# A change to a kernel

A Trainium2 kernel in raw Bass. Each change is traced through the code before it is run; then its result is given, and at the end why.

## The inputs

From the reference program:

~~~python
kernel_name = 'mk_seq_postln_d2_jaxref_r8_0f54eb'
~~~

The reference program's inputs, by name, type and shape:

~~~text
L0_attn_x: float32 [1, 2048, 128]
L0_attn_W_dkv: float32 [128, 32]
L0_attn_W_uk: float32 [32, 512]
L0_attn_W_uv: float32 [32, 512]
L0_attn_W_dq: float32 [128, 64]
L0_attn_W_uq: float32 [64, 512]
L0_attn_W_qr: float32 [64, 256]
L0_attn_W_kr: float32 [128, 32]
L0_attn_W_out: float32 [512, 128]
L0_attn_idx_wq: float32 [128, 256]
L0_attn_idx_wk: float32 [128, 64]
L0_attn_idx_w: float32 [4]
L0_attn_raw_delta: float32 [16]
L0_ffn_w_router: float32 [128, 32]
L0_ffn_w_gate: float32 [32, 128, 128]
L0_ffn_w_up: float32 [32, 128, 128]
L0_ffn_w_down: float32 [32, 128, 128]
L1_attn_gate_W: float32 [1152, 128]
L1_attn_value_W: float32 [128, 128]
L1_attn_gamma: float32 [128]
L1_attn_beta: float32 [128]
L1_ffn_Wg: float32 [8, 128]
L1_ffn_W1: float32 [8, 128, 88]
L1_ffn_W3: float32 [8, 128, 88]
L1_ffn_W2: float32 [8, 88, 128]
L1_ffn_Ws1: float32 [128, 176]
L1_ffn_Ws3: float32 [128, 176]
L1_ffn_Ws2: float32 [176, 128]
~~~

## The kernel

This version passes the check below. Parts that the changes do not touch are left out, as marked.

~~~python
from contextlib import ExitStack
import numpy as np
import concourse.bass as bass
from concourse import mybir
F32 = mybir.dt.float32
U32 = mybir.dt.uint32
ALU = mybir.AluOpType
ACT = mybir.ActivationFunctionType
P = 128
L = 2048
D = 128
NT = L // P
# ... lines 13 to 38 left out
E1, H1 = 8, 88
NHC = E1 + 2
CH = 512
NCH = L // CH
TPC = CH // P
# ... lines 44 to 154 left out
def program(nc, dram, out):
    with ExitStack() as ctx:
        def sb(name, shape, dt=F32):
            return ctx.enter_context(nc.sbuf_tensor(name, shape, dt))
# ... lines 159 to 202 left out
        QF = sb("QF", [P, NH, P])
# ... lines 204 to 208 left out
        S = sb("S", [P, 2, NS])
# ... lines 210 to 244 left out
        w_up = xT[:, 0:2 * NHC * H1].rearrange("p (a e n) -> p a e n", a=2, e=NHC)
        w_down = cq_region[0:H1, 0:NHC * D].rearrange("p (e n) -> p e n", e=NHC)
        gamma = cq_region[:, NHC * D:(NHC + 1) * D]
        beta = cq_region[:, (NHC + 1) * D:(NHC + 2) * D]
        w_g8 = cq_region[:, (NHC + 2) * D:(NHC + 2) * D + E1]
# ... lines 250 to 256 left out
        names = """ld_cst ld_x ld_w ld_raw ld_late zeroed z_ready zslots kv_mm
# ... lines 258 to 260 left out
            y_mm y_add bn ln_a x1_n x1d x1_t x1_cp lg_mm lg_e rt_a rt cum_mm lg_cp rte plc slots_ready ld_l1""".split()
# ... lines 262 to 276 left out
        with nc.Block() as block:
            @block.sync
            def _(sp):
# ... lines 280 to 326 left out
                sp.dma_start(w_up[:, 0, 0:E1, :], dram["W1"]).then_inc(s["ld_l1"], 16)
                sp.dma_start(w_up[:, 1, 0:E1, :], dram["W3"]).then_inc(s["ld_l1"], 16)
                sp.dma_start(w_up[:, 0, E1:, :], dram["Ws1"]).then_inc(s["ld_l1"], 16)
                sp.dma_start(w_up[:, 1, E1:, :], dram["Ws3"]).then_inc(s["ld_l1"], 16)
# ... lines 331 to 333 left out
                sp.dma_start(w_down[:, 0:E1, :], dram["W2"]).then_inc(s["ld_l1"], 16)
                sp.dma_start(w_down[:, E1:, :], dram["Ws2"]).then_inc(s["ld_l1"], 16)
# ... lines 336 to 372 left out
            def _(pe):
# ... lines 374 to 495 left out
                def cumulate(t):
                    pe.wait_ge(s["rt"], 5 * t + 4)
# ... lines 498 to 541 left out
            def _(act):
                act.wait_ge(s["ld_raw"], 16)
                act.activation(dlt[:, 0, :], raw[:, :], ACT.Exp, scale=-1.0).then_inc(s["rope_a"], 1)
# ... lines 545 to 564 left out
                for h in range(2):
                    act.wait_ge(s["mu"], h + 1)
                    m = kmu[:, 8 * h:8 * h + 8, :]
                    act.activation(m, m, ACT.Exp).then_inc(s["key_l"], 1)
# ... lines 569 to 592 left out
                def q_softplus(t):
# ... lines 594 to 598 left out
                    act.activation(qe[:, :, :, :], qe[:, :, :, :], ACT.Exp).then_inc(s["q_e"], 1)
# ... lines 600 to 612 left out
                def exps(n):
# ... lines 614 to 618 left out
                    act.activation(PR[:, n % 4, 0:NS], S[:, n % 2, :], ACT.Exp, bias=nmin[:, n % 2:n % 2 + 1],
# ... lines 620 to 642 left out
                def norm_scale(t):
# ... lines 644 to 647 left out
                    act.activation(lnv[:, 1, 0:1], lnv[:, 0, 0:1], ACT.Exp, scale=-0.5).then_inc(s["ln_a"], 1)
# ... lines 649 to 653 left out
                def gate_exp(t):
                    act.wait_ge(s["rt"], 5 * t + 1)
                    act.activation(rex[:, :], rlog[:, :], ACT.Exp, bias=rsm[:, 0:1],
# ... lines 657 to 693 left out
            def _(dve):
# ... lines 695 to 702 left out
                link(dve.tensor_scalar(dlt[:, 2, :], dlt[:, 1, :], float(-2 * np.pi), float(np.pi),
# ... lines 704 to 848 left out
                def route(t):
# ... lines 850 to 856 left out
                    dve.tensor_scalar(rsm[:, 0:1], r8[:, 0:1], -1.0, None, ALU.mult).then_inc(s["rt"], 1)
                    dve.max_index(out=r8i[:, :], in_max=r8[:, :], in_values=rlog[:, :]).then_inc(s["rt"], 1)
                    dve.wait_ge(s["rt"], 5 * t + 2)
                    dve.tensor_copy(rsm[:, 2:3], r8i[:, 0:1]).then_inc(s["rt"], 1)
                    dve.wait_ge(s["rt"], 5 * t + 3)
                    dve.tensor_scalar(onehot[:, :], cst[:, C_IOTA:C_IOTA + E0], rsm[:, 2:3], None,
                                      ALU.is_equal).then_inc(s["rt"], 1)
                def place(t):
                    dve.wait_ge(s["cum_mm"], t + 1)
                    dve.tensor_tensor(ohsum[:, :], ohsum[:, :], onehot[:, :], ALU.add).then_inc(s["rt"], 1)
# ... lines 867 to 871 left out
                    dve.tensor_scalar(rsm[:, 4:5], rsm[:, 3:4], float(C0), None, ALU.is_le).then_inc(s["rt_a"], 1)
                    dve.reciprocal(rsm[:, 5:6], rsm[:, 1:2]).then_inc(s["rt_a"], 1)
                    dve.scalar_tensor_tensor(out=rsm[:, 6:7], in0=rsm[:, 2:3], scalar=float(C0), in1=rsm[:, 3:4],
# ... lines 875 to 879 left out
                    dve.tensor_scalar(slot_out[:, t:t + 1], rsm[:, 6:7], -1.0, float(NSLOT - 1), ALU.add,
# ... lines 881 to 885 left out
                    st, b = divmod(n, NB)
                    if 0 <= n + 1 < NT * NB:
                        g_rotate(n + 1)
                    if 0 <= n - 3 < NT * NB:
                        s_minimum(n - 3)
                    if 0 <= n - 5 < NT * NB:
                        row_inverse(n - 5)
                    if 0 <= st + 1 < NT:
                        if b == 1:
                            q_min(st + 1)
                        if b == 2:
                            q_rotate(st + 1, 0)
                        if b == 3:
                            q_rotate(st + 1, 1)
                    if 0 <= st - 2 < NT:
                        if b == 1:
                            add_and_stats(st - 2)
                        if b == 2:
                            normalize(st - 2)
                        if b == 5:
                            route(st - 2)
                        if b == 7:
                            place(st - 2)
                    for kind, t, i in index_steps.get(n, ()):
                        if kind == "sum":
                            combine(t, i)
                            if i == chunks_of(t) - 1:
                                index_mask(t)
                        else:
                            topk_step(t, i)
        flat = G[:, :, :, :].rearrange("p a g n -> p (a g n)")
        strips = {}
        for region, view, parts in (
                ("G", flat, (("x2", NT * D), ("x2T", L), ("vT", L + 2 * ROLL), ("acc", CH), ("tmp", CH), ("mvs", 64))),
                ("R", R[:, :, :, :].rearrange("p a h n -> p (a h n)"), (("yg", NT * D), ("sig", 4 * CH))),
                ("SC", SC[:, :, :].rearrange("p a n -> p (a n)"),
                 (("xb", NXB * EG * D), ("xbT", 2 * EG * C0), ("yb", 2 * EG * D))),
                ("Q", Q[:, :, :, :].rearrange("p a q h -> p (a q h)"), (("x3", 2 * CH), ("x3T", 2 * CH))),
                ("OT", ot_region[:, :], (("sl", 2 * CH), ("hd", 2 * CH))),
                ("OT, before", ot_region[:, :], (("hid", 2 * EG * C0), ("sil", 2 * EG * C0))),
                ("KT", KT[:, :, :, :].rearrange("p a g n -> p (a g n)"), (("n1", CH), ("s2", CH))),
                ("QF", QF[:, :, :].rearrange("p h n -> p (h n)"), (("accf", CH), ("res", CH))),
                ("PT", PT[:, :, :].rearrange("p a n -> p (a n)"), (("tmpP", CH),)),
                ("PR", PR[:, :, :].rearrange("p a n -> p (a n)"), (("accP", CH),))):
            at = 0
            for name, size in parts:
                strips[name] = view[:, at:at + size]
                at += size
            assert at <= view.shape[1], (region, at)
        second_part(nc, dram, out, ctx, sem, strips, dict(
            cst=cst, ident=ident, xr=xr, gm=gm, slot_out=slot_out, w_ex=w_ex, s_we=s_we, load_experts=load_experts,
            w_value=w_value, w_gates=w_gates, w_up=w_up, w_down=w_down, gamma=gamma, beta=beta, w_g8=w_g8,
            xslots=xslots, yslots=yslots, banks=[psK, psX, psI[0], psI[1], psS[0], psP, psS[1], psM]))
def second_part(nc, dram, out, ctx, sem, m, k):
    cst, ident, xr, gm, w_ex, s_we = k["cst"], k["ident"], k["xr"], k["gm"], k["w_ex"], k["s_we"]
    w_value, w_gates, w_up, w_down = k["w_value"], k["w_gates"], k["w_up"], k["w_down"]
    gamma, beta, w_g8 = k["gamma"], k["beta"], k["w_g8"]
    bank = k["banks"]
    GC = EG * C0
    xb = m["xb"].rearrange("p (a e n) -> p a e n", a=NXB, e=EG)
    yb = m["yb"].rearrange("p (a e n) -> p a e n", a=2, e=EG)
    xbT = m["xbT"].rearrange("p (a n) -> p a n", a=2)
    hid = m["hid"].rearrange("p (a n) -> p a n", a=2)
    sil = m["sil"].rearrange("p (a n) -> p a n", a=2)
    yg = m["yg"].rearrange("p (t n) -> p t n", t=NT)
    x2 = m["x2"].rearrange("p (t n) -> p t n", t=NT)
    x2T, vT = m["x2T"], m["vT"]
    sig = m["sig"].rearrange("p (a n) -> p a n", a=4)
    acc, tmp, accP, tmpP = m["acc"], m["tmp"], m["accP"], m["tmpP"]
    x3 = m["x3"].rearrange("p (a t n) -> p a t n", a=2, t=TPC)
    x3T = m["x3T"].rearrange("p (a n) -> p a n", a=2)
    sl = m["sl"].rearrange("p (a n) -> p a n", a=2)
    hd = m["hd"].rearrange("p (a n) -> p a n", a=2)
    n1 = m["n1"].rearrange("p (t n) -> p t n", t=TPC)
    s2 = m["s2"].rearrange("p (t n) -> p t n", t=TPC)
    accf = m["accf"].rearrange("p (t n) -> p t n", t=TPC)
    res = m["res"].rearrange("p (t n) -> p t n", t=TPC)
    def sb(name, shape, dt=F32):
        return ctx.enter_context(nc.sbuf_tensor(name, shape, dt))
    stt = sb("stt", [P, TPC, 6])
# ... lines 966 to 971 stand in the diff
    t8 = sb("t8", [P, TPC, 8])
    t8i = sb("t8i", [P, TPC, 8], U32)
    t8f = sb("t8f", [P, TPC, 8])
    oh = sb("oh", [P, 2, TPC, E1])
    wt = sb("wt", [P, 2, TPC, E1])
    den = sb("den", [P, 2, TPC])
    out_rows = out.rearrange("(c t p) d -> c p t d", t=TPC, p=P)
    names = """xbt xbt_cp gate up silu hid y_mm y_cp y_st z ln pool_r x2_n x2_t x2_cp v_mm v_cp wrap
        x2b gt_mm sig prod prodP acc_done o_t lnc lnp x3_t x3_cp lg_mm rt lexp wts h_mm g_mm sl hd root d_mm dacc fin st_out
        halfset""".split()
    s = {n: sem("t_" + n) for n in names}
    s_xb = [sem(f"t_xb{i}") for i in range(NXB)]
# ... lines 984 to 990 stand in the diff
    ORDER = (E1, E1 + 1) + tuple(range(E1))
    with nc.Block() as block:
        @block.sync
        def _(sp):
            def load_slots(g):
                if g >= NXB:
                    sp.wait_ge(s["xbt"], g - NXB + 1)
                sp.dma_start(xb[0:C0, g % NXB, :, :],
                             k["xslots"][GC * g:GC * (g + 1), :].rearrange("(e c) d -> c e d", c=C0)
                             ).then_inc(s_xb[g % NXB], 16)
            for g in range(NXB):
                load_slots(g)
            for g in range(NXB, NEG):
                load_slots(g)
                if g < NEG - 1:
                    sp.wait_ge(s["y_mm"], g - NXB + 1)
                    k["load_experts"](sp, g + 1)
            for c in range(NCH):
                sp.wait_ge(s["fin"], c + 1)
                sp.dma_start(out_rows[c], res).then_inc(s_out[c % 2], 16)
                sp.wait_ge(s_out[c % 2], 16 * (c // 2 + 1))
# ... lines 1012 to 1018 stand in the diff
                pool.indirect_dma_start(yg[:, t, :], None, k["yslots"],
                                        bass.IndirectOffsetOnAxis(ap=k["slot_out"][:, t:t + 1], axis=0)
                                        ).then_inc(s_yg[t // TPC], 16)
            done = [0]
            def root(n_stats):
                pool.wait_ge(s["ln"], n_stats)
                pool.tensor_scalar(rstd[:, :], mv[:, :, 1], LN_EPS, None, ALU.add).then_inc(s["pool_r"], 1)
                done[0] += 1
                pool.wait_ge(s["pool_r"], done[0])
                pool.tensor_tensor(rstd[:, :], rstd[:, :], half[:, :], ALU.pow).then_inc(s["pool_r"], 1)
                done[0] += 1
            pool.wait_ge(s["x2_t"], NCH)
            for c in range(NCH):
                pool.tensor_tensor(x2[:, TPC * c:TPC * (c + 1), :], x2[:, TPC * c:TPC * (c + 1), :],
                                   beta[:, None, :].to_broadcast([P, TPC, D]), ALU.add).then_inc(s["x2b"], 1)
            pool.wait_ge(s["wrap"], 2)
            seen = 8 * NCH
            for j in range(-1, NCH + 1):
                if j + 1 < NCH:
                    c = j + 1
                    for i, g in enumerate(POOL_GATES):
                        n = NGATE * c + g
                        base = (2 * NPG - 1) * c
                        v = vT[:, ROLL + SHIFTS[g] + CH * c:ROLL + SHIFTS[g] + CH * (c + 1)]
                        pool.wait_ge(s["sig"], n + 1)
                        if i == 0:
                            if c >= 1:
                                pool.wait_ge(s["acc_done"], c)
                            pool.tensor_tensor(accP, v, sig[:, n % 4, :], ALU.mult).then_inc(s["prodP"], 1)
                        else:
                            pool.wait_ge(s["prodP"], base + 2 * i - 1)
# ... lines 1050 to 1055 stand in the diff
                if j + 1 < NCH:
                    seen += 8
                    root(seen)
                    pool.wait_ge(s["lnc"], 8 * c + 4)
                    pool.tensor_tensor(n1, n1, gamma[:, None, :].to_broadcast([P, TPC, D]),
                                       ALU.mult).then_inc(s["lnp"], 1)
                    pool.wait_ge(s["lnp"], 2 * c + 1)
                    pool.tensor_tensor(s2, n1, x2[:, TPC * c:TPC * (c + 1), :], ALU.add).then_inc(s["lnp"], 1)
                    seen += 8
                    root(seen)
        @block.tensor
        def _(pe):
            gate_bank, up_bank = (bank[2], bank[6]), (bank[3], bank[7])
            def expert_transpose(g):
                pe.wait_ge(s_xb[g % NXB], 16 * (g // NXB + 1))
                if g >= 2:
                    pe.wait_ge(s["xbt_cp"], g - 1)
                for e in range(EG):
                    mm = pe.transpose(bank[g % 2][:, C0 * e:C0 * (e + 1)], xb[0:C0, g % NXB, e, :],
                                      ident[0:C0, 0:C0])
                mm.then_inc(s["xbt"], 1)
            def expert_up(g):
                pe.wait_ge(s["xbt_cp"], g + 1)
                pe.wait_ge(s_we[g % NEW], 48 * (g // NEW + 1))
                if g >= 2:
                    pe.wait_ge(s["silu"], g - 1)
                for e in range(EG):
                    mm = pe.matmul(gate_bank[g % 2][:, C0 * e:C0 * (e + 1)], w_ex[g % NEW][:, 0, e, :],
                                   xbT[:, g % 2, C0 * e:C0 * (e + 1)], start=True, stop=True, skip_group_check=True)
                mm.then_inc(s["gate"], 1)
                if g >= 2:
                    pe.wait_ge(s["hid"], g - 1)
                for e in range(EG):
                    mm = pe.matmul(up_bank[g % 2][:, C0 * e:C0 * (e + 1)], w_ex[g % NEW][:, 1, e, :],
                                   xbT[:, g % 2, C0 * e:C0 * (e + 1)], start=True, stop=True, skip_group_check=True)
                mm.then_inc(s["up"], 1)
            def expert_down(g):
                pe.wait_ge(s["hid"], g + 1)
                if g >= 2:
                    pe.wait_ge(s["y_cp"], g - 1)
                for e in range(EG):
                    mm = pe.matmul(bank[4 + g % 2][0:C0, D * e:D * (e + 1)], hid[:, g % 2, C0 * e:C0 * (e + 1)],
                                   w_ex[g % NEW][:, 2, e, :], start=True, stop=True, skip_group_check=True)
                mm.then_inc(s["y_mm"], 1)
            expert_transpose(0)
            for g in range(NEG):
                if g + 1 < NEG:
                    expert_transpose(g + 1)
                expert_up(g)
                if g >= 1:
                    expert_down(g - 1)
            expert_down(NEG - 1)
            for c in range(NCH):
                pe.wait_ge(s["x2_n"], TPC * (c + 1))
                if c >= 2:
                    pe.wait_ge(s["x2_cp"], c - 1)
                for t in range(TPC):
                    mm = pe.transpose(bank[c % 2][:, P * t:P * (t + 1)], x2[:, TPC * c + t, :], ident)
                mm.then_inc(s["x2_t"], 1)
            for c in range(NCH):
                pe.wait_ge(s["x2_cp"], c + 1)
                pe.matmul(bank[2 + c][:, :], w_value, x2T[:, CH * c:CH * (c + 1)], start=True,
                          stop=True).then_inc(s["v_mm"], 1)
            def gates(c):
                for g in range(NGATE):
                    n = NGATE * c + g
                    if n == 0:
                        pe.wait_ge(s["x2_cp"], NCH)
                    if n >= 2:
                        pe.wait_ge(s["sig"], n - 1)
                    if g == 0 and c >= 1:
                        pe.wait_ge(s["x3_cp"], c)
                        pe.wait_ge(s["rt"], 14 * c - 12)
                    pe.matmul(bank[n % 2][:, :], w_gates[:, D * g:D * (g + 1)], x2T[:, CH * c:CH * (c + 1)],
                              start=True, stop=True).then_inc(s["gt_mm"], 1)
            def mixed_transpose(c):
                pe.wait_ge(s["acc_done"], c + 1)
                pe.wait_ge(s["sig"], NGATE * (c + 1))
                for t in range(TPC):
                    mm = pe.transpose(bank[0][:, P * t:P * (t + 1)], acc[:, P * t:P * (t + 1)], ident)
                mm.then_inc(s["o_t"], 1)
            def x3_transpose(c):
                pe.wait_ge(s["lnc"], 8 * (c + 1))
                for t in range(TPC):
                    mm = pe.transpose(bank[0][:, P * t:P * (t + 1)], x3[:, c % 2, t, :], ident)
                mm.then_inc(s["x3_t"], 1)
            def route_logits(c):
                pe.wait_ge(s["x3_cp"], c + 1)
                for t in range(TPC):
                    mm = pe.matmul(bank[1][:, E1 * t:E1 * (t + 1)], x3T[:, c % 2, P * t:P * (t + 1)], w_g8,
                                   start=True, stop=True, skip_group_check=True)
                mm.then_inc(s["lg_mm"], 1)
            def ffn_up(c, i):
                n = NHC * c + i
                if n == 0:
                    pe.wait_ge(s["v_cp"], NCH)
                if n >= 2:
                    pe.wait_ge(s["sl"], n - 1)
                    pe.wait_ge(s["hd"], n - 1)
                e = ORDER[i]
                pe.matmul(bank[2 + 2 * (n % 2)][0:H1, :], w_up[:, 0, e, :], x3T[:, c % 2, :], start=True,
                          stop=True).then_inc(s["h_mm"], 1)
                pe.matmul(bank[3 + 2 * (n % 2)][0:H1, :], w_up[:, 1, e, :], x3T[:, c % 2, :], start=True,
                          stop=True).then_inc(s["g_mm"], 1)
            def ffn_down(c, i):
                n = NHC * c + i
                m_ = 9 * c + i - 1
                if m_ >= 2:
                    pe.wait_ge(s["dacc"], m_ - 1)
                pe.wait_ge(s["hd"], n + 1)
                parts = (0, 1) if i == 1 else (i,)
                for t in range(TPC):
                    for p in parts:
                        mm = pe.matmul(bank[6 + m_ % 2][:, D * t:D * (t + 1)],
                                       hd[0:H1, (NHC * c + p) % 2, P * t:P * (t + 1)], w_down[:, ORDER[p], :],
                                       start=(p == parts[0]), stop=(p == parts[-1]), skip_group_check=True)
                mm.then_inc(s["d_mm"], 1)
            for j in range(-1, NCH):
                if j + 1 < NCH:
                    gates(j + 1)
                for i in range(NHC + 1):
                    if j >= 0 and i < NHC:
                        ffn_up(j, i)
# ... lines 1179 to 1189 stand in the diff
            def expert_silu(g):
                act.wait_ge(s["gate"], g + 1)
                if g >= 2:
                    act.wait_ge(s["hid"], g - 1)
                act.activation(sil[:, g % 2, :], (bank[2], bank[6])[g % 2][:, 0:GC], ACT.Silu).then_inc(s["silu"], 1)
            def expert_store(g):
                act.wait_ge(s["y_mm"], g + 1)
                if g >= 2:
                    act.wait_ge(s_yst[g % 2], 16 * (g // 2))
                act.activation(yb[0:C0, g % 2, :, :].rearrange("p e n -> p (e n)"), bank[4 + g % 2][0:C0, :],
                               ACT.Copy).then_inc(s["y_cp"], 1)
                act.wait_ge(s["y_cp"], g + 1)
                act.dma_start(k["yslots"][GC * g:GC * (g + 1), :].rearrange("(e c) d -> c e d", c=C0),
                              yb[0:C0, g % 2, :, :]).then_inc(s_yst[g % 2], 16)
            for g in range(NEG):
                expert_silu(g)
                if g >= 1:
                    expert_store(g - 1)
            expert_store(NEG - 1)
            act.preload_act_table_set("natural_log_exp_and_others")
            for c in range(NCH):
                act.wait_ge(s["ln"], 8 * (c + 1))
                if c >= 1:
                    act.wait_ge(s["x2_n"], TPC * c)
                act.activation(rstd[:, :], mv[:, :, 1], ACT.Ln, bias=cst[:, C_EPS:C_EPS + 1]).then_inc(s["root"], 1)
                act.wait_ge(s["root"], 2 * c + 1)
                act.activation(rstd[:, :], rstd[:, :], ACT.Exp, scale=-0.5).then_inc(s["root"], 1)
                act.wait_ge(s["x2_t"], c + 1)
                act.activation(x2T[:, CH * c:CH * (c + 1)], bank[c % 2][:, :], ACT.Copy).then_inc(s["x2_cp"], 1)
            act.preload_act_table_set("sigmoid_and_others")
            for c in range(NCH):
                act.wait_ge(s["v_mm"], c + 1)
                act.activation(vT[:, ROLL + CH * c:ROLL + CH * (c + 1)], bank[2 + c][:, :],
                               ACT.Copy).then_inc(s["v_cp"], 1)
            act.wait_ge(s["v_cp"], NCH)
            act.activation(vT[:, 0:ROLL], vT[:, L:L + ROLL], ACT.Copy).then_inc(s["wrap"], 1)
            act.activation(vT[:, ROLL + L:], vT[:, ROLL:2 * ROLL], ACT.Copy).then_inc(s["wrap"], 1)
            for j in range(-1, NCH):
                if j + 1 < NCH:
                    c = j + 1
                    for g in range(NGATE):
                        n = NGATE * c + g
                        act.wait_ge(s["gt_mm"], n + 1)
# ... lines 1233 to 1241 stand in the diff
                        act.activation(x3T[:, (j + 1) % 2, :], bank[0][:, :], ACT.Copy).then_inc(s["x3_cp"], 1)
                    if j >= 0:
                        n = NHC * j + i
                        act.wait_ge(s["h_mm"], n + 1)
                        if n >= 2:
                            act.wait_ge(s["hd"], n - 1)
                        act.activation(sl[0:H1, n % 2, :], bank[2 + 2 * (n % 2)][0:H1, :],
                                       ACT.Silu).then_inc(s["sl"], 1)
        @block.vector
        def _(dve):
            def expert_copy(g):
                dve.wait_ge(s["xbt"], g + 1)
                if g >= 2:
                    dve.wait_ge(s["up"], g - 1)
                dve.tensor_copy(xbT[:, g % 2, :], bank[g % 2][:, 0:GC]).then_inc(s["xbt_cp"], 1)
            expert_copy(0)
            for g in range(NEG):
                if g + 1 < NEG:
                    expert_copy(g + 1)
                dve.wait_ge(s["silu"], g + 1)
                dve.wait_ge(s["up"], g + 1)
                if g >= 2:
                    dve.wait_ge(s["y_mm"], g - 1)
                dve.tensor_tensor(hid[:, g % 2, :], sil[:, g % 2, :], (bank[3], bank[7])[g % 2][:, 0:GC],
                                  ALU.mult).then_inc(s["hid"], 1)
            for c in range(NCH):
                dve.wait_ge(s_yg[c], 16 * TPC)
                for i in range(TPC):
                    t = TPC * c + i
                    dve.scalar_tensor_tensor(out=yg[:, t, :], in0=yg[:, t, :], scalar=gm[:, t:t + 1],
                                             in1=xr[:, t, :], op0=ALU.mult, op1=ALU.add).then_inc(s["z"], 1)
                for i in range(TPC):
                    t = TPC * c + i
                    dve.wait_ge(s["z"], t + 1)
                    if c >= 1 and i == 0:
                        dve.wait_ge(s["x2_n"], TPC * c)
                    dve.bn_stats(out=stt[:, i, :], in_=yg[:, t, :]).then_inc(s["ln"], 1)
                for i in range(TPC):
                    dve.wait_ge(s["ln"], 8 * c + i + 1)
                    dve.bn_aggr(out=mv[:, i, :], in_=stt[:, i, :]).then_inc(s["ln"], 1)
                dve.wait_ge(s["root"], 2 * (c + 1))
                for i in range(TPC):
                    t = TPC * c + i
                    dve.tensor_scalar(x2[:, t, :], yg[:, t, :], mv[:, i, 0:1], rstd[:, i:i + 1], ALU.subtract,
                                      ALU.mult).then_inc(s["x2_n"], 1)
            lnn = [8 * NCH]
            pooln = [0]
            def statistics(src, after):
                after()
                for i in range(TPC):
                    dve.bn_stats(out=stt[:, i, :], in_=src(i)).then_inc(s["ln"], 1)
                    lnn[0] += 1
                for i in range(TPC):
                    dve.wait_ge(s["ln"], lnn[0] - TPC + i + 1)
                    dve.bn_aggr(out=mv[:, i, :], in_=stt[:, i, :]).then_inc(s["ln"], 1)
                lnn[0] += TPC
            def wait_root():
                pooln[0] += 2
                dve.wait_ge(s["pool_r"], pooln[0])
            def product(c, g):
                i = DVE_GATES.index(g)
                n = NGATE * c + g
                base = (2 * NDG - 1) * c
                v = vT[:, ROLL + SHIFTS[g] + CH * c:ROLL + SHIFTS[g] + CH * (c + 1)]
                dve.wait_ge(s["sig"], n + 1)
                if i == 0:
                    if c == 0:
                        dve.wait_ge(s["wrap"], 2)
                    else:
                        dve.wait_ge(s["o_t"], c)
                    dve.tensor_tensor(acc, v, sig[:, n % 4, :], ALU.mult).then_inc(s["prod"], 1)
                else:
                    dve.tensor_tensor(tmp, v, sig[:, n % 4, :], ALU.mult).then_inc(s["prod"], 1)
                    dve.wait_ge(s["prod"], base + 2 * i)
                    dve.tensor_tensor(acc, acc, tmp, ALU.add).then_inc(s["prod"], 1)
                    dve.wait_ge(s["prod"], base + 2 * i + 1)
            def mix_sum(c):
                dve.wait_ge(s["prodP"], (2 * NPG - 1) * (c + 1))
                dve.tensor_tensor(acc, acc, accP, ALU.add).then_inc(s["acc_done"], 1)
            def norm1(c):
                statistics(lambda i: bank[0][:, P * i:P * (i + 1)], lambda: dve.wait_ge(s["o_t"], c + 1))
            def norm2(c):
                wait_root()
                for i in range(TPC):
                    dve.tensor_scalar(n1[:, i, :], bank[0][:, P * i:P * (i + 1)], mv[:, i, 0:1], rstd[:, i:i + 1],
                                      ALU.subtract, ALU.mult).then_inc(s["lnc"], 1)
            def norm2_statistics(c):
                statistics(lambda i: s2[:, i, :], lambda: dve.wait_ge(s["lnp"], 2 * (c + 1)))
            def norm3(c):
                wait_root()
                for i in range(TPC):
                    dve.tensor_scalar(x3[:, c % 2, i, :], s2[:, i, :], mv[:, i, 0:1], rstd[:, i:i + 1],
                                      ALU.subtract, ALU.mult).then_inc(s["lnc"], 1)
            def route_max(c):
                b = 14 * c
                dve.wait_ge(s["lg_mm"], c + 1)
                l4 = bank[1][:, 0:TPC * E1].rearrange("p (t e) -> p t e", t=TPC)
                dve.tensor_reduce(lmax[:, :], l4, mybir.AxisListType.X, ALU.max).then_inc(s["rt"], 1)
# ... lines 1340 to 1346 stand in the diff
                dve.wait_ge(s["rt"], b + 3)
                dve.reciprocal(lsum[:, :], lsum[:, :]).then_inc(s["rt"], 1)
                dve.wait_ge(s["rt"], b + 4)
                dve.tensor_tensor(lg[:, :, :], lg[:, :, :], lsum[:, :, None].to_broadcast([P, TPC, E1]),
                                  ALU.mult).then_inc(s["rt"], 1)
                dve.wait_ge(s["rt"], b + 5)
                for i in range(TPC):
                    ins = dve.max(out=t8[:, i, :], in_=lg[:, i, :])
                ins.then_inc(s["rt"], 1)
                dve.wait_ge(s["rt"], b + 6)
                for i in range(TPC):
                    ins = dve.max_index(out=t8i[:, i, :], in_max=t8[:, i, :], in_values=lg[:, i, :])
# ... lines 1359 to 1364 stand in the diff
                iota = cst[:, None, C_IOTA:C_IOTA + E1].to_broadcast([P, TPC, E1])
                for i in range(2):
                    dve.tensor_tensor(oh[:, i, :, :], iota, t8f[:, :, i:i + 1].to_broadcast([P, TPC, E1]),
                                      ALU.is_equal).then_inc(s["rt"], 1)
                dve.wait_ge(s["rt"], b + 12)
                dve.reciprocal(den[:, 1, :], den[:, 0, :]).then_inc(s["rt"], 1)
                for i in range(2):
                    ins = dve.tensor_tensor(oh[:, i, :, :], oh[:, i, :, :],
                                            t8[:, :, i:i + 1].to_broadcast([P, TPC, E1]), ALU.mult)
                ins.then_inc(s["rt"], 1)
                dve.wait_ge(s["rt"], b + 14)
                dve.tensor_tensor(oh[:, 0, :, :], oh[:, 0, :, :], oh[:, 1, :, :], ALU.add).then_inc(s["wts"], 1)
                dve.wait_ge(s["wts"], 2 * c + 1)
                dve.tensor_tensor(wt[:, c % 2, :, :], oh[:, 0, :, :], den[:, 1, :, None].to_broadcast([P, TPC, E1]),
                                  ALU.mult).then_inc(s["wts"], 1)
            def hidden(c, i):
                n = NHC * c + i
                dve.wait_ge(s["sl"], n + 1)
                dve.wait_ge(s["g_mm"], n + 1)
                if n >= 2:
                    if i == 2:
                        dve.wait_ge(s["d_mm"], 9 * c + 1)
                    elif i < 2:
                        dve.wait_ge(s["d_mm"], 9 * (c - 1) + 8 + i)
                    else:
                        dve.wait_ge(s["d_mm"], 9 * c + i - 2)
                dve.tensor_tensor(hd[0:H1, n % 2, :], sl[0:H1, n % 2, :], bank[3 + 2 * (n % 2)][0:H1, :],
                                  ALU.mult).then_inc(s["hd"], 1)
            def accumulate(c, i):
                m_ = 9 * c + i - 1
                dve.wait_ge(s["d_mm"], m_ + 1)
                src = bank[6 + m_ % 2][:, :].rearrange("p (t n) -> p t n", t=TPC)
# ... lines 1397 to 1402 stand in the diff
                    if i == 2:
                        dve.wait_ge(s["wts"], 2 * c + 2)
                    for t in range(TPC):
                        ins = dve.scalar_tensor_tensor(out=accf[:, t, :], in0=src[:, t, :],
                                                       scalar=wt[:, c % 2, t, e:e + 1], in1=accf[:, t, :],
                                                       op0=ALU.mult, op1=ALU.add)
                    ins.then_inc(s["dacc"], 1)
            def finish_statistics(c):
                statistics(lambda i: accf[:, i, :], lambda: dve.wait_ge(s["dacc"], 9 * (c + 1)))
            def finish(c):
                wait_root()
                if c >= 1:
                    dve.wait_ge(s_out[(c - 1) % 2], 16 * ((c - 1) // 2 + 1))
                for i in range(TPC):
                    ins = dve.tensor_scalar(res[:, i, :], accf[:, i, :], mv[:, i, 0:1], rstd[:, i:i + 1],
                                            ALU.subtract, ALU.mult)
                ins.then_inc(s["fin"], 1)
            for j in range(-1, NCH):
                nx = j + 1 < NCH
# ... lines 1422 to 1438 stand in the diff
                            norm1(j + 1)
                        if i == 3:
                            norm2(j + 1)
                        if i == 5:
# ... lines 1443 to 1449 stand in the diff
def wait_product(act, s, n, dve_gates, pool_gates):
    c, g = divmod(n, NGATE)
    if g in pool_gates:
        i = pool_gates.index(g)
        act.wait_ge(s["prodP"], (2 * len(pool_gates) - 1) * c + max(2 * i, 1))
    else:
        i = dve_gates.index(g)
        act.wait_ge(s["prod"], (2 * len(dve_gates) - 1) * c + max(2 * i, 1))
def kernel(**inputs):
    import concourse.bacc as _bacc
    from concourse.bass_utils import run_bass_kernel_spmd as _run
    def a(name):
        return np.asarray(inputs[name])
    consts, tables = shape_constants()
    raw = a("L0_attn_raw_delta")
    x = a("L0_attn_x").reshape(L, D)
    def heads(w, rows):
        return np.ascontiguousarray(w.reshape(rows, NH, DH).transpose(2, 1, 0))
    arrays = {
        "cst": consts,
        "tab": tables,
        "raw": np.concatenate([np.tile(raw, (P, 1)), np.tile(raw, P // HALF)[:, None]], 1),
        "xT": np.ascontiguousarray(x.T),
        "x": np.ascontiguousarray(x.reshape(NT, P, D).transpose(1, 0, 2)),
        "idx_wk": a("L0_attn_idx_wk"),
        "idx_wq": a("L0_attn_idx_wq"),
        "idx_w": np.tile(a("L0_attn_idx_w"), (P, 1)),
        "W_kr": a("L0_attn_W_kr"),
        "W_dkv": a("L0_attn_W_dkv"),
        "W_dq": a("L0_attn_W_dq"),
        "W_qr": a("L0_attn_W_qr"),
        "W_uqT": heads(a("L0_attn_W_uq"), CQ),
        "W_ukT": heads(a("L0_attn_W_uk"), CKV),
        "W_uvT": heads(a("L0_attn_W_uv"), CKV),
        "W_out": np.ascontiguousarray(a("L0_attn_W_out").reshape(NH, DH, D).transpose(1, 0, 2)),
        "w_router": a("L0_ffn_w_router"),
        "w_gate": a("L0_ffn_w_gate"),
        "w_up": a("L0_ffn_w_up"),
        "w_down": a("L0_ffn_w_down"),
        "gate_W": np.ascontiguousarray(a("L1_attn_gate_W").T),
        "value_W": np.ascontiguousarray(a("L1_attn_value_W").T),
        "gamma": np.tile(a("L1_attn_gamma"), (P, 1)),
        "beta": np.tile(a("L1_attn_beta"), (P, 1)),
        "Wg": np.ascontiguousarray(a("L1_ffn_Wg").T),
        "W1": np.ascontiguousarray(a("L1_ffn_W1").transpose(1, 0, 2)),
        "W3": np.ascontiguousarray(a("L1_ffn_W3").transpose(1, 0, 2)),
        "W2": np.ascontiguousarray(a("L1_ffn_W2").transpose(1, 0, 2)),
        "Ws1": np.ascontiguousarray(a("L1_ffn_Ws1").reshape(D, 2, H1)),
        "Ws3": np.ascontiguousarray(a("L1_ffn_Ws3").reshape(D, 2, H1)),
        "Ws2": np.ascontiguousarray(a("L1_ffn_Ws2").reshape(2, H1, D).transpose(1, 0, 2)),
    }
    nc = _bacc.Bacc("TRN2", target_bir_lowering=False, num_devices=1)
    sent = {f"in_{n}": np.ascontiguousarray(v) for n, v in arrays.items()}
    dram = {n: nc.dram_tensor(f"in_{n}", v.shape, F32, kind="ExternalInput").ap() for n, v in arrays.items()}
    out = nc.dram_tensor("out_0", (L, D), F32, kind="ExternalOutput").ap()
    program(nc, dram, out)
    r = _run(nc, [sent], core_ids=[0])
    return r.results[0]["out_0"].reshape(1, L, D)
~~~

## The check

Each version is built for the chip and then run in the instruction-level simulator with its race detector on. The run must end, and the outputs must be finite and agree with the reference within bounds. A version can fail by a data race, a semaphore race, a deadlock, NaN or inf, wrong values, a read of memory that it has not written, or a refusal by the build. The simulator fills memory that was never written with NaN and refuses most reads of bytes that still belong to an earlier tile. The race detector takes semaphore waits and drains, with what follows from them, as order. Queue order serves between TensorE's matmuls and transposes, except in the row-tile case below; on another engine it does not order a compute instruction's write after an earlier compute instruction's read, whatever the distance. It also counts as data races, when nothing orders them, two engines on one PSUM bank and 32-partition quadrant, reads included; two matmuls from different row tiles of one tiling mode into one bank and quadrant; and two Pool instructions in which different Q7 cores both read or both write the same 16 partitions, the cores being counted from each operand's start partition. A wait on an engine's compute instruction covers its earlier compute instructions. Most reads of SBUF or PSUM bytes last written under another tensor's name are refused, padding included.

## Change 1, to the kernel above

~~~diff
--- before.py
+++ after.py
@@ -966,6 +966,7 @@
     mv = sb("mv2", [P, TPC, 2])
     rstd = sb("rstd", [P, TPC])
     half = sb("half", [P, TPC])
+    euler = sb("euler", [P, TPC * E1])
     lg = sb("lg", [P, TPC, E1])
     lmax = sb("lmax", [P, TPC])
     lsum = sb("lsum", [P, TPC])
@@ -984,7 +985,7 @@
     s_yst = [sem(f"t_yst{i}") for i in range(2)]
     s_yg = [sem(f"t_yg{c}") for c in range(NCH)]
     s_out = [sem(f"t_out{i}") for i in range(2)]
-    POOL_GATES = (2, 5, 8)
+    POOL_GATES = (1, 4, 7)
     NPG = len(POOL_GATES)
     DVE_GATES = tuple(i for i in range(NGATE) if i not in POOL_GATES)
     NDG = len(DVE_GATES)
@@ -1012,7 +1013,8 @@
         @block.gpsimd
         def _(pool):
             pool.memset(half[:, :], -0.5).then_inc(s["halfset"], 1)
-            pool.wait_ge(s["halfset"], 1)
+            pool.memset(euler[:, :], float(np.e)).then_inc(s["halfset"], 1)
+            pool.wait_ge(s["halfset"], 2)
             for i in range(2):
                 pool.wait_ge(s_yst[i], 16 * NEG // 2)
             for t in range(NT):
@@ -1050,6 +1052,10 @@
                             pool.tensor_tensor(tmpP, v, sig[:, n % 4, :], ALU.mult).then_inc(s["prodP"], 1)
                             pool.wait_ge(s["prodP"], base + 2 * i)
                             pool.tensor_tensor(accP, accP, tmpP, ALU.add).then_inc(s["prodP"], 1)
+                if 0 <= j < NCH:
+                    pool.wait_ge(s["rt"], 14 * j + 2)
+                    pool.tensor_tensor(lg[:, :, :], euler[:, :].rearrange("p (t e) -> p t e", t=TPC), lg[:, :, :],
+                                       ALU.pow).then_inc(s["lexp"], 1)
                 if j >= 1:
                     seen += 8
                     root(seen)
@@ -1179,11 +1185,11 @@
                     if j >= 0 and i >= 2:
                         ffn_down(j, i - 1)
                     if j + 1 < NCH:
-                        if i == 1:
+                        if i == 2:
                             mixed_transpose(j + 1)
                         if i == 7:
                             x3_transpose(j + 1)
-                        if i == 9:
+                        if i == 8:
                             route_logits(j + 1)
         @block.scalar
         def _(act):
@@ -1233,9 +1239,6 @@
                         if n >= 4:
                             wait_product(act, s, n - 4, DVE_GATES, POOL_GATES)
                         act.activation(sig[:, n % 4, :], bank[n % 2][:, :], ACT.Sigmoid).then_inc(s["sig"], 1)
-                if j >= 0:
-                    act.wait_ge(s["rt"], 14 * j + 2)
-                    act.activation(lg[:, :, :], lg[:, :, :], ACT.Exp).then_inc(s["lexp"], 1)
                 for i in range(NHC):
                     if j + 1 < NCH and i == 8:
                         act.wait_ge(s["x3_t"], j + 2)
@@ -1340,7 +1343,7 @@
                 dve.wait_ge(s["rt"], b + 1)
                 dve.tensor_tensor(lg[:, :, :], l4, lmax[:, :, None].to_broadcast([P, TPC, E1]),
                                   ALU.subtract).then_inc(s["rt"], 1)
-            def route_weights(c):
+            def route_top(c):
                 b = 14 * c
                 dve.wait_ge(s["lexp"], c + 1)
                 dve.tensor_reduce(lsum[:, :], lg[:, :, :], mybir.AxisListType.X, ALU.add).then_inc(s["rt"], 1)
@@ -1359,6 +1362,8 @@
                 ins.then_inc(s["rt"], 1)
                 dve.wait_ge(s["rt"], b + 7)
                 dve.tensor_copy(t8f[:, :, :], t8i[:, :, :]).then_inc(s["rt"], 1)
+            def route_weights(c):
+                b = 14 * c
                 dve.tensor_tensor(den[:, 0, :], t8[:, :, 0], t8[:, :, 1], ALU.add).then_inc(s["rt"], 1)
                 dve.wait_ge(s["rt"], b + 9)
                 dve.tensor_scalar(den[:, 0, :], den[:, 0, :], SUM_EPS, None, ALU.add).then_inc(s["rt"], 1)
@@ -1397,6 +1402,8 @@
                 if m_ >= 1:
                     dve.wait_ge(s["dacc"], m_)
                 if i == 1:
+                    if c >= 1:
+                        dve.wait_ge(s["fin"], c)
                     dve.tensor_tensor(accf, src, x3[:, c % 2, :, :], ALU.add).then_inc(s["dacc"], 1)
                 else:
                     e = ORDER[i]
@@ -1422,17 +1429,22 @@
                 if nx:
                     for g in DVE_GATES:
                         product(j + 1, g)
-                    mix_sum(j + 1)
-                if j >= 1:
-                    finish_statistics(j - 1)
                 for i in range(NHC + 1):
                     if j >= 0 and i < NHC:
                         hidden(j, i)
+                    if i == 1 and nx:
+                        mix_sum(j + 1)
+                    if i == 1 and j >= 1:
+                        finish_statistics(j - 1)
+                    if i == 1 and j >= 0:
+                        route_top(j)
+                    if i == 2 and j >= 1:
+                        finish(j - 1)
+                    if j >= 0 and i == NHC and nx:
+                        route_max(j + 1)
                     if j >= 0 and i >= 2:
                         accumulate(j, i - 1)
-                    if i == 1 and j >= 1:
-                        finish(j - 1)
-                    if i == 1 and j >= 0:
+                    if i == 2 and j >= 0:
                         route_weights(j)
                     if nx:
                         if i == 2:
@@ -1443,7 +1455,7 @@
                             norm2_statistics(j + 1)
                         if i == 6:
                             norm3(j + 1)
-                        if i == 10:
+                        if i == NHC and j < 0:
                             route_max(j + 1)
             finish_statistics(NCH - 1)
             finish(NCH - 1)
~~~

### Trace

1. Hunks in order.
 - A new SBUF tensor `euler` is added, [128, 32] fp32, 128 bytes per partition.
 - `POOL_GATES` goes from (2, 5, 8) to (1, 4, 7), so `DVE_GATES` becomes 0, 2, 3, 5, 6, 8 and any above 8.
 - Pool memsets `euler` to e, and the `halfset` wait becomes 2.
 - Pool gets a `pow` on `lg` after `rt` 14j+2, incrementing `lexp`.
 - On PE, `mixed_transpose` (bank 0) moves from i=1 to i=2 and `route_logits` (bank 1) from i=9 to i=8.
 - ACT loses its `rt` wait and the `Exp` on `lg`.
 - `route_weights` is split into `route_top` and `route_weights`.
 - `accumulate(c, 1)` gains a wait on `fin` >= c.
 - The DVE loop is reordered: `mix_sum`, `finish_statistics` and `route_top` at i=1; `finish` and `route_weights` at i=2; `route_max` at i=NHC=10.

2. `euler`. Two Pool memsets increment `halfset` to 2, and Pool waits for 2 before anything else. Only Pool reads `euler`, so it is written under its own name first. The growth is 128 bytes and the total cannot be formed. Closed.

3. Pool gates. Does any count assume (2, 5, 8)? The first gate gives `prodP` base+1. Later gates give base+2i for the product and base+2i+1 for the add. `wait_product` uses `max(2*i, 1)` with the index from the tuple. For n=1, i=0 needs 1; n=4 needs 2; n=7 needs 4. On DVE, gate 2 has i=1 and needs 2. The count per chunk stays 2·3−1=5 on Pool. Sigmoid n waits only for product n−4, and both consumers take gates in ascending order, so no cycle forms. `acc` starts at gate 0, still on DVE, after `o_t` >= c. Closed.

4. The `pow`. Operands are `euler` viewed [128, 4, 8] and `lg` [128, 4, 8], both SBUF, so the Trainium skill's rule in "PSUM — Partial Sum Buffer" against GpSimd on PSUM is kept. `root` uses in0 as base and in1 as exponent; here in0 is e and in1 is logit minus max. The result is exp of a value at most 0, hence finite. All operands start at partition 0, so each Q7 core keeps its own partitions.

5. Order on `lg`. `route_max(j)` writes it with `rt` 14j+2, which Pool waits for. `route_top(j)` waits `lexp` j+1. Its multiply waits b+4, `max` waits b+5, `max_index` waits b+6, and DVE waits b+7 before the copy. `route_max(j+1)` overwrites `lg` after that wait on DVE. Closed by `dve.wait_ge(s["rt"], b + 7)`.

6. `rt` counts after the split. `route_max` gives b+1 and b+2. `route_top` gives b+3 to b+8. `route_weights` gives b+9 (sum), b+10 (eps), b+11 and b+12 (`oh`), b+13 (reciprocal), b+14 (`oh` product). Nothing placed between the halves touches `rt`. Is `t8f` finished before the `is_equal` reads? The wait for b+9 covers the copy at b+8. `t8` is covered by b+6. For the next chunk, `t8` is rewritten after the b+14 wait, and `den[:, 1]` and `oh` after `wts` 2c+2 in `accumulate(c, 2)` at i=3. Closed.

7. Does the new Pool order deadlock? At j=0 Pool does products of chunk 1, the `pow` after `rt` 2, then `root` for norm1(1). `rt` 2 comes from DVE at j=−1, i=10. At j=1: products of chunk 2, `pow` after `rt` 16, root for `finish_statistics(0)`, root for norm1(2). DVE does `mix_sum(2)`, `finish_statistics(0)`, `route_top(1)`, `finish(0)`, then norm1(2). The `ln` and `pool_r` order agrees. At j=NCH−1 there is a `pow` and the finish root; at j=NCH only the finish root. Closed.

8. `mix_sum` behind hidden(j, 0) and hidden(j, 1). These need `sl` and `g_mm`. ACT first finishes all sigmoids of chunk j+1, which need gate matmuls and products, and PE, DVE and Pool issue those first. hidden(j, 1) waits `d_mm` 9j, from ffn_down(j−1, 9), which needs `dacc` 9j−2, from i=8 of the previous trip. PE at i=2 runs ffn_up(j, 2) needing hidden(j, 0), ffn_down(j, 1) needing hidden(j, 1), then `mixed_transpose` needing `mix_sum`; all three precede DVE i=2. hidden(j, 2) needs `d_mm` 9j+1, issued before the transpose. No cycle. Pool's next `accP` write waits `acc_done` c. Closed.

9. `accf`, `mv` and `rstd` around `finish`. Finish(j−1) reads all three at i=2, then `accumulate(j, 1)` writes `accf` in the same trip. DVE needs a wait for a write after a read here. The added `dve.wait_ge(s["fin"], c)` with c=j is met by finish(j−1), which was issued just before. The same wait stands before norm1(j+1) rewrites `stt` and `mv`. Pool rewrites `rstd` only after norm1's `ln` increments. `finish_statistics(j−1)` waits `dacc` 9j, which lies behind norm3's reads. Closed, without a cycle.

10. Banks 0 and 1. `mixed_transpose` waits for every sigmoid of its chunk, so both gate banks are free. `x3_transpose` waits `lnc` 8(c+1), after DVE's reads of bank 0. `route_logits` at i=8 waits `x3_cp` j+2. ACT gives it at its i=8 after `x3_t`, issued at PE i=7; ACT's earlier silus need only h_mm up to i=7 and `hd` up to i=5. Closed. DVE reads bank 1 at i=10, and PE's next gates wait `rt` 14c−12=14(c−1)+2, the end of `route_max(c−1)`. ACT reads the gate banks only after `gt_mm` behind that wait.

11. `route_max(j+1)` before accumulate(j, 9): PE's `lg_mm` was issued at i=8 and does not need that accumulate. At j=−1 the `i == NHC and j < 0` branch runs it once; for j>=0 only the earlier branch does. `rt` stays in step.

12. Waits lost on ACT. Did the removed `rt` wait protect anything besides `lg`? `sl` writes wait `hd` n−1, `sig` writes wait products, and `x3T` writes stand after `h_mm` waits covering older PE reads of that half, older `route_logits` included. The remaining functions are Sigmoid, Silu and Copy. None relied on it.

13. Weighing. No fault was met. The riskiest new access is `accumulate(j, 1)` overwriting `accf` right behind finish(j−1), closed by the `fin` wait. Next is the Pool `pow` on `lg`, closed by `rt` 14j+2 and `lexp`. A clean run is the forecast; the residual risk lies in left-out lines.

Verdict before the run: it passes the check (chance of passing: 90 in 100).

### Result

The version passed the check.

## Why change 1 passed

A near version failed with a data race:

~~~text
RaceCondition: Single-core race (core 0)
WRITE(QF) without proper synchronization with prior op READ(QF) which is DVE instruction #1619, but this WRITE is only synchronized with DVE instructions through #1616.
Prior Instruction I-13311 : DVE TensorScalarPtr wait:S[t_pool_r]>=10 out=[dt.float32@QF_set+512:[[1024, 128], [1, 128]]] in=[dt.float32@QF_set:[[1024, 128], [1, 128]], dt.float32@mv2_set:[[8, 128], [1, 1]], dt.float32@rstd_set:[[4, 128], [1, 1]]] op0=AluOpType.subtract reverse0=False op1=AluOpType.mult reverse1=False apply_transpose=False is_tensor_scalar_addr=False is_scalar_tensor_tensor=False is_tensor_tensor_scan=False negate_second_output=False 
[cut]
~~~

From that version to this one:

~~~diff
--- before.py
+++ after.py
@@ -1403,4 +1403,6 @@
                     dve.wait_ge(s["dacc"], m_)
                 if i == 1:
+                    if c >= 1:
+                        dve.wait_ge(s["fin"], c)
                     dve.tensor_tensor(accf, src, x3[:, c % 2, :, :], ALU.add).then_inc(s["dacc"], 1)
                 else:
~~~

The weakest place is the reuse of `accf` in QF. Change 1 moves `finish(j - 1)` to i == 2, directly ahead of `accumulate(j, 1)`, which overwrites `accf`. Both run on DVE. The rule, from the check's text and the message, is that queue order does not order a write after an earlier read on a compute engine other than TensorE.

The near version lacks `dve.wait_ge(s["fin"], c)`. Its message names the read: `wait:S[t_pool_r]>=10`, input QF at offset 0, output at +512. The waits count 2 and 4 for chunk 0's norms, 6 and 8 for chunk 1's, and 10 for `finish(0)`, so this is its first `tensor_scalar`, DVE #1619. The writer is cut off; likely it is `accumulate(1, 1)`. That write was ordered only through #1616. Its other waits reach no further: `d_mm` 10 follows hidden(1, 1) and `dacc` is 9, both before `finish(0)`.

The added wait needs `fin` >= 1, given by `finish(0)`'s last instruction, and a wait covers earlier ones. `finish(0)` is already issued, so nothing deadlocks.

In the kernel before the change, `finish` at i == 1 was followed by the whole of `route_weights(j)`. Its DVE self-waits, such as `rt` b + 14, stood before `accumulate(j, 1)` at i == 2. The Trainium skill reports stale same-engine read-after-write.

The trace in hindsight. The forecast was right. Step 9 decided it: it saw that DVE "needs a wait for a write after a read here" and closed it with the `fin` wait, the line whose absence failed the near version. Step 7's order of norms and roots can be checked in full, since the kernel and the diff together print the whole DVE loop and the whole Pool loop. The simulator pass settles for this build the open doubts on `pow` with `euler` as base and on deadlock; how either behaves on a chip was not run.

To carry over. When a consumer is moved next to the instruction that overwrites its input on the same DVE queue, check whether the block formerly between them held the self-waits that ordered the two, and whether a new wait on the consumer's own semaphore replaces them.
